# Bounding the number of row gathers in flight per buffer on the Pool queue, with a table of running arrival counts to wait on

A Trainium2 kernel in raw Bass, reviewed for correctness before it was run.

## The reference

~~~python
import numpy as np
import jax
import jax.numpy as jnp
def _softmax(x, axis=-1):
    return jax.nn.softmax(x, axis=axis)
def _gelu(x):
    return jax.nn.gelu(x, approximate=True)
def _silu(x):
    return jax.nn.silu(x)
def _sigmoid(x):
    return jax.nn.sigmoid(x)
def _layernorm(x, axis=-1, eps=1e-05):
    m = jnp.mean(x, axis=axis, keepdims=True)
    v = jnp.var(x, axis=axis, keepdims=True)
    return (x - m) / jnp.sqrt(v + eps)
def _scatter_add(tgt, idx, src, axis=0):
    return tgt.at[idx].add(src)
def _segment_sum(src, seg, n):
    return jax.ops.segment_sum(src, seg, n)
kernel_name = 'mk_rec_standalone_d1_rec_r8_12985b'
def setup_inputs(seed: int=0):
    np.random.seed(seed)
    _w = jnp.asarray
    def _rec_inputs():
        import jax
        import jax.numpy as jnp
        _rk = jax.random.key(seed)
        r_ids = jax.random.randint(jax.random.fold_in(_rk, 1), (512, 32, 20), 0, 12500, jnp.int32)
        r_lengths = jax.random.randint(jax.random.fold_in(_rk, 2), (512, 32), 0, 21, jnp.int32)
        return (r_ids, r_lengths)
    r_ids, r_lengths = _rec_inputs()
    def _L0_rec_setup():
        import jax, jax.numpy as jnp
        import numpy as np
        B, F, V, L, E = (512, 32, 12500, 20, 64)
        key = jax.random.key(seed)
        k1, k2, k3 = jax.random.split(key, 3)
        ids = jax.random.randint(k1, (B, F, L), 0, V, dtype=jnp.int64)
        lengths = jax.random.randint(k2, (B, F), 0, L + 1, dtype=jnp.int64)
        tables = jax.random.normal(k3, (F, V, E), dtype=jnp.float32) * 0.02
        return {'ids': ids, 'lengths': lengths, 'tables': tables}
    _L0_rec_all = _L0_rec_setup()
    _L0_rec_in = {k: v for k, v in _L0_rec_all.items() if k in ('tables',)}
    del _L0_rec_all
    return {'r_ids': r_ids, 'r_lengths': r_lengths, 'L0_rec_tables': _L0_rec_in['tables']}
def reference(r_ids, r_lengths, L0_rec_tables):
    import jax
    import jax.numpy as jnp
    def _L0_rec_ref(ids, lengths, tables):
        import jax, jax.numpy as jnp
        import numpy as np
        B, F, V, L, E = (512, 32, 12500, 20, 64)
        F_, V_, E_ = tables.shape
        Bq, _, L_ = ids.shape
        flat = tables.reshape(F_ * V_, E_)
        offs = jnp.arange(F_, dtype=ids.dtype)[None, :, None] * V_
        emb = flat[ids + offs]
        mask = (jnp.arange(L_) < lengths[..., None]).astype(emb.dtype)
        pooled = jnp.einsum('bfle,bfl->bfe', emb, mask)
        out = pooled.reshape(Bq, F_ * E_)
        return jnp.nan_to_num(out)
    y = _L0_rec_ref(r_ids, r_lengths, L0_rec_tables)
    return y
_drawn_inputs = setup_inputs
def setup_inputs(seed=0):
    import zlib
    import numpy as np
    out = dict(_drawn_inputs(seed))
    spreads = {}
    factors = {}
    for name, (base, spread) in spreads.items():
        noise = np.random.default_rng([zlib.crc32(name.encode()), seed]).standard_normal(out[name].shape)
        drawn = base * np.exp(spread * noise) if base else spread * noise
        out[name] = jnp.asarray(drawn.astype(out[name].dtype))
    for name, factor in factors.items():
        out[name] = (out[name] * factor).astype(out[name].dtype)
    return out
~~~

## The kernel before

This version passed the check below.

~~~python
from contextlib import ExitStack
import concourse.bass as bass
from concourse import mybir
P = 128
M = 18
TRIO = 3
GROUP = 2 * TRIO
SETS = 2
PARTS = 3
CHUNKS = 7
PER_CHUNK = 6
PAIRS = PER_CHUNK // 2
AHEAD = 2
BUFFERS = 8
SLOTS = BUFFERS // 2
PUT_AT = 0
PARTED_AT = {0: 9, 1: 13, 2: 17, 3: 21, 4: 25, 5: 29}
PARTED_BY_VECTOR = {12: 6}
ADDS = (0, 5, 8, 13), (2, 6, 11)
FIRST_ADD = 2, 8
DEPTHS_AT = CHUNKS
LOOKUPS_AT = {CHUNKS + 1: (1, 5), CHUNKS + 3: (5, 10), CHUNKS + 5: (10, 14), 2 * CHUNKS + 1: (14, M)}
READ_FIRST, READ_SECOND, CLEAN = 1, CHUNKS + 1, CHUNKS + 3
SKIP = 1 << 22
DMA_SCRATCH = 15 * 1024
FMAX = 3.4028234663852886e38
MAGIC = 12582912.0
BYTE_UNIT = 2.0 ** -6
UPPER = 256.0
ALU = mybir.AluOpType
ACT = mybir.ActivationFunctionType
F32 = mybir.dt.float32
F16 = mybir.dt.float16
BF16 = mybir.dt.bfloat16
F8 = mybir.dt.float8e3
I16 = mybir.dt.int16
I32 = mybir.dt.int32
U8 = mybir.dt.uint8
AX_X = mybir.AxisListType.X
def geometry(B, V):
    J = -(-V // P)
    HALF = B // 2
    return J, HALF, 1 + CHUNKS * PER_CHUNK
def build_embedding_bag(nc, ids, lengths, tables, lookup_ids, lookup_lengths, lookup_place, ramps, triangle,
                        out_counted, out_gathered):
    B, F, L = ids.shape
    _, V, E = tables.shape
    J, HALF, GROUPS = geometry(B, V)
    G = F - M
    BLOCKS = B // P
    TILES = BLOCKS * G
    RANKS = TILES * P
    RECORD = L + 1
    WIDE = J * TRIO
    ROOM = -(-WIDE // 4) * 4
    JC = J // CHUNKS
    CE = JC * E
    HALVES = M * 2
    N = HALVES * GROUPS
    P_COLUMNS = GROUPS + 1
    LAST = GROUPS - 1
    EVICTIONS = 1 + CHUNKS * PAIRS
    LAST_BAGS = HALF - LAST * GROUP
    LAST_WORDS = LAST_BAGS // 2
    BODIES = TILES // BUFFERS
    STAGES = 2 * CHUNKS
    assert TILES % BUFFERS == 0 and BUFFERS % 2 == 0 and BODIES > 1
    assert J % CHUNKS == 0 and GROUPS * GROUP >= HALF and PER_CHUNK % 2 == 0 and CHUNKS * PER_CHUNK == LAST
    assert STAGES % AHEAD == 0 and P_COLUMNS % 2 == 0 and L < 32 and LAST_BAGS == 4 and 2 * EVICTIONS % SETS == 0
    assert TRIO * L <= 64 and WIDE <= 512 and HALF == 2 * P and 2 * PARTS * E <= 512
    assert (M - 1) * V + J * P <= F * V and F * V + SKIP < 1 << 24
    table_rows = tables.rearrange("f v e -> (f v) e")
    sorted_records = nc.dram_tensor("sorted_records", (RANKS, RECORD), I32, kind="Internal").ap()
    counted_bags = out_counted.rearrange("(h b) n -> h b n", h=2)
    counted_rows = counted_bags[:, 0:LAST * GROUP].rearrange("h (g x s) n -> g s h x n", x=2, s=TRIO)
    STORES = 2 * TRIO + LAST_WORDS
    added_at = {}
    for f in range(M):
        for stage in ADDS[f % 2]:
            if (f, stage) >= FIRST_ADD and len(added_at) < TILES:
                added_at[f, stage] = len(added_at)
    LEFT = len(added_at)
    with ExitStack() as ctx:
        def sb(name, shape, dt):
            return ctx.enter_context(nc.sbuf_tensor(name, shape, dt))
        def psum(name, shape, dt):
            return ctx.enter_context(nc.psum_tensor(name, shape, dt))
        def sem(name):
            return ctx.enter_context(nc.semaphore(name))
        count_words = [sb(f"counts{h}", [P, J * HALF // 4], I32) for h in range(2)]
        words = [w[:].bitcast(I16).rearrange("p (j w) -> p j w", w=HALF // 2) for w in count_words]
        counts = [w[:].bitcast(F8).rearrange("p (j w x) -> p j w x", w=HALF // 2, x=2) for w in count_words]
        table = sb("table", [P, PARTS, J * E], F32)
        onehot_p = sb("onehot_p", [P, AHEAD, PAIRS + 1, P, 2], BF16)
        onehot_j = sb("onehot_j", [P, AHEAD, PER_CHUNK + 1, ROOM], BF16)
        ramp = sb("ramp", [P, 2 * P + ROOM], F16)
        place = sb("place", [P, 2], F32)
        worth = sb("worth", [P, 2], F16)
        after_lower = sb("after_lower", [P, 1], F32)
        back_a_slot = sb("back_a_slot", [P, 1], F32)
        lane = sb("lane", [P, 1], I32)
        minus_eye = sb("minus_eye", [P, P], BF16)
        p_of = sb("p_of", [P, HALVES, P_COLUMNS], F16)
        j_of = sb("j_of", [P, N], F16)
        pooled = sb("pooled", [P, BLOCKS * E], F32)
        pooled_rows = pooled[:].rearrange("p (h x e) -> p h x e", h=2, x=2)
        row_now = sb("row_now", [P, BUFFERS, RECORD], I32)
        rows = sb("rows", [P, BUFFERS, L * E], F32)
        zeros = sb("zeros", [P, L * E], F32)
        records = sb("records", [P, TILES, RECORD], I32)
        gathered = sb("gathered", [P, BUFFERS * E], F32)
        place_now = sb("place_now", [P, BUFFERS], I32)
        rank = sb("rank", [P, TILES], I32)
        depth = sb("depth", [P, TILES], I32)
        arrival = sb("arrival", [P, TILES], I32)
        is_nan = sb("is_nan", [P, max(BLOCKS, SLOTS) * E], U8)
        FIRST_HALVES = slice(0, 2)
        def columns(halves):
            return slice(halves.start * GROUPS, halves.stop * GROUPS)
        lookups = rows[:].rearrange("p s n -> p (s n)")
        look_id, look_len = (lookups[:, k * N:(k + 1) * N].bitcast(I32) for k in range(2))
        work_a, work_b = (lookups[:, k * N:(k + 1) * N] for k in range(2, 4))
        scratch = [table[:, part, (CHUNKS - 3) * CE:] for part in (1, 2)]
        at = [0, 0]
        def piece(n, dt=I32, where=0):
            at[where] += n
            v = scratch[where][:, at[where] - n:at[where]]
            return v if dt == F32 else v.bitcast(dt)
        id_tile = piece(TILES * L, where=1).rearrange("p (k n) -> p k n", k=BLOCKS)
        len_tile = piece(TILES, where=1)
        lens = piece(TILES, F32, where=1)
        first_row = piece(G * L, where=1).rearrange("p (f l) -> p f l", l=L)
        position = piece(G * L, F32, where=1).rearrange("p (f l) -> p f l", l=L)
        masked_words = piece(G * L, where=1)
        masked, spots = (x.rearrange("p (f l) -> p f l", l=L) for x in (masked_words.bitcast(F32), masked_words))
        value = piece(L + 1)
        last_rank = piece(TILES)
        length = piece(TILES, F32)
        has = piece((L + 1) * TILES, F32)
        until = piece((L + 1) * TILES, F32)
        before = piece(L + 1, F32)
        shift = piece(L + 1, F32)
        below = piece(L + 1, F32)
        rank_f, depth_f, arrival_f = (piece(TILES, F32, where=1) for _ in range(3))
        halves = piece(P + L + 1, F16, where=1)
        tri, has_sum, before_h = halves[:, 0:2 * P], halves[:, 2 * P:2 * P + L + 1], halves[:, 2 * P + L + 1:2 * (P + L + 1)]
        pairs = [psum(f"pairs{s}", [P, 2, 512], F32) for s in range(SETS)]
        rest = psum("rest", [P, 2, 512], F32)
        sums = [psum(f"sums{h}", [P, 512], F32) for h in range(2)]
        ramps_in = sem("ramps_in")
        first_lookups_in = sem("first_lookups_in")
        other_lookups_in = sem("other_lookups_in")
        lookups_weighed = sem("lookups_weighed")
        weighing_step = sem("weighing_step")
        rows_step = sem("rows_step")
        ranks_ready = sem("ranks_ready")
        lookups_read = sem("lookups_read")
        gather_ids_in = sem("gather_ids_in")
        triangle_in = sem("triangle_in")
        iotas_done = sem("iotas_done")
        prepared = sem("prepared")
        zeros_ready = sem("zeros_ready")
        table_in = [sem(f"table_in{c}") for c in range(CHUNKS)]
        rest_done = sem("rest_done")
        eye_ready = sem("eye_ready")
        rest_begun = sem("rest_begun")
        chunk_copied = sem("chunk_copied")
        rest_ready = sem("rest_ready")
        middle_ready = sem("middle_ready")
        low_ready = sem("low_ready")
        low_saved = sem("low_saved")
        parts_ready = sem("parts_ready")
        table_used = sem("table_used")
        onehots_ready = sem("onehots_ready")
        counted = sem("counted")
        counts_saved = sem("counts_saved")
        products_begun = sem("products_begun")
        sums_done = sem("sums_done")
        sums_read = sem("sums_read")
        pooled_scaled = sem("pooled_scaled")
        clean_step = sem("clean_step")
        pooled_ready = sem("pooled_ready")
        pooled_stored = sem("pooled_stored")
        lengths_in = sem("lengths_in")
        length_counts = sem("length_counts")
        ranked = sem("ranked")
        records_ready = sem("records_ready")
        records_out = sem("records_out")
        depths_ready = sem("depths_ready")
        buffer_ready = [sem(f"buffer_ready{k}") for k in range(BUFFERS)]
        rows_in = [sem(f"rows_in{k}") for k in range(BUFFERS)]
        fill_begun = sem("fill_begun")
        added = sem("added")
        gathered_ready = sem("gathered_ready")
        gathered_stored = [sem(f"gathered_stored{x}") for x in range(2)]
        def group(f, h, c, i):
            return f * (2 * GROUPS) + c * PER_CHUNK + (h * GROUPS + i + 1)
        def eviction(f, h, c, q):
            return f * (2 * EVICTIONS) + c * PAIRS + (h * EVICTIONS + q + 1)
        def eviction_at(stage, q):
            return eviction(stage // STAGES, stage // CHUNKS % 2, stage % CHUNKS, q)
        def slot(h, c, q):
            return (h * CHUNKS + c) * PAIRS + q
        by_vector = sorted(PARTED_BY_VECTOR.values())
        begun_in = {u: c for c, u in PARTED_AT.items()}
        PARTED = len(PARTED_AT)
        def parted(f, c):
            return f * PARTED + sorted(PARTED_AT).index(c) + 1
        def halves_of(c):
            return [slice(c * CE + x * CE // 2, c * CE + (x + 1) * CE // 2) for x in range(2)]
        def both_halves(part, c):
            return table[:, part, c * CE:(c + 1) * CE].rearrange("p (x n) -> p x n", x=2)
        def upper_halves(part):
            return table[:, part, :].bitcast(BF16).rearrange("p (n x) -> p n x", x=2)[:, :, 1]
        def lookup_group(c, i):
            return LAST if i < 0 else c * PER_CHUNK + i
        def onehot_set(h, c, i):
            return h % AHEAD if i < 0 else (h * CHUNKS + c) % AHEAD
        def buffer_p(i):
            return (0, 0) if i < 0 else (1 + i // 2, i % 2)
        def pair(h, c, q):
            return pairs[(h * EVICTIONS + c * PAIRS + q + 1) % SETS]
        def sorted_tile(t):
            return TILES - 1 - t // 2 if t % 2 == 0 else t // 2
        def column(t):
            return t % BUFFERS * BODIES + t // BUFFERS
        def known(n, below):
            return isinstance(n, int) and n < below
        block = ctx.enter_context(nc.Block())
        @block.sync
        def _(sp):
            first, other = columns(FIRST_HALVES), columns(slice(2, HALVES))
            sp.dma_start(place[:], lookup_place).then_inc(ramps_in, 16)
            sp.dma_start(look_id[:, first], lookup_ids[:, first]).then_inc(first_lookups_in, 16)
            sp.dma_start(look_len[:, first], lookup_lengths[:, first]).then_inc(first_lookups_in, 16)
            sp.dma_start(ramp[:, 0:2 * P + WIDE], ramps).then_inc(ramps_in, 16)
            def load(f, c):
                src = table_rows[f * V:f * V + J * P, :].rearrange("(p j) e -> p (j e)", j=J)
                sp.dma_start(table[:, 0, c * CE:(c + 1) * CE], src[:, c * CE:(c + 1) * CE]).then_inc(table_in[c], 16)
            def reload(f, c):
                if c < CHUNKS - 1:
                    sp.wait_ge(table_used, (f - 1) * (CHUNKS - 1) + c + 1)
                else:
                    sp.wait_ge(sums_done, 2 * f)
                load(f, c)
            def store(f):
                sp.wait_ge(pooled_ready, f + 1)
                for s in range(TRIO):
                    for h in range(2):
                        sp.dma_start(counted_rows[:, s, h, :, f * E:(f + 1) * E],
                                     pooled_rows[s:LAST * TRIO:TRIO, h]).then_inc(pooled_stored, 16)
                for w, there in enumerate((slice(LAST * GROUP, HALF, 3), slice(LAST * GROUP + 1, HALF - 1))):
                    sp.dma_start(counted_bags[:, there, f * E:(f + 1) * E],
                                 pooled_rows[LAST * TRIO + w:LAST * TRIO + w + 1]).then_inc(pooled_stored, 16)
            def fill_zeros(t):
                sp.dma_start(rows[:, t % BUFFERS, :], zeros[:]).then_inc(buffer_ready[t % BUFFERS], 16)
            def fill_records(t):
                s = sorted_tile(t)
                sp.dma_start(row_now[:, t % BUFFERS, :],
                             sorted_records[s * P:(s + 1) * P, :]).then_inc(buffer_ready[t % BUFFERS], 16)
            def refill(t):
                if t < TILES:
                    sp.wait_ge(added, t - BUFFERS + 1)
                    fill_zeros(t)
                    fill_records(t)
            for c in range(CHUNKS):
                load(0, c)
                if c == 2:
                    sp.dma_start(look_id[:, other], lookup_ids[:, other]).then_inc(other_lookups_in, 16)
                    sp.dma_start(look_len[:, other], lookup_lengths[:, other]).then_inc(other_lookups_in, 16)
            sp.wait_ge(zeros_ready, 1)
            sp.wait_ge(lookups_read, 1)
            for t in range(BUFFERS):
                fill_zeros(t)
            for f in range(1, M):
                for stage in range(STAGES):
                    if (f, stage) in added_at:
                        refill(added_at[f, stage] + BUFFERS)
                    if stage < CHUNKS:
                        reload(f, stage)
                    if (f, stage) == (1, CHUNKS):
                        sp.wait_ge(records_out, 16 * TILES)
                        for t in range(BUFFERS):
                            fill_records(t)
                    if stage == CLEAN + 1:
                        store(f - 1)
            for t in range(LEFT, TILES):
                refill(t + BUFFERS)
            store(M - 1)
            sp.wait_ge(pooled_stored, 16 * STORES * M)
        @block.gpsimd
        def _(pool):
            for out, pattern, base, by in (
                (value, [[1, L + 1]], 0, 0),
                (first_row, [[V, G], [0, L]], M * V, 0),
                (spots, [[0, G], [1, L]], 0, 0),
                (records[:, :, L], [[P, TILES]], 0, 1),
                (lane[:], [[1, 1]], 0, 1),
            ) + tuple(
                (last_rank[:, column(k):column(k) + BODIES],
                 [[(sorted_tile(k + BUFFERS) - sorted_tile(k)) * P, BODIES]], sorted_tile(k) * P + P - 1, 0)
                for k in range(BUFFERS)
            ):
                nc.gpsimd.iota(out, pattern=pattern, base=base, channel_multiplier=by).then_inc(iotas_done, 1)
            last_row = pool.to_reg(F * V - 1)
            def weigh_lookups():
                moved = 2 * L - 0.5
                pool.wait_ge(iotas_done, 5 + BUFFERS)
                nc.gpsimd.tensor_scalar(worth[:, 0:1], lane[:], 63.5, UPPER - 1, ALU.is_gt, ALU.mult).then_inc(weighing_step, 1)
                nc.gpsimd.tensor_scalar(worth[:, 1:2], lane[:], moved, UPPER - 1, ALU.is_gt, ALU.mult).then_inc(weighing_step, 1)
                nc.gpsimd.tensor_scalar(back_a_slot[:], lane[:], moved, -1.0, ALU.is_gt, ALU.mult).then_inc(weighing_step, 1)
                nc.gpsimd.tensor_scalar(after_lower[:], lane[:], 63.5, 1.0, ALU.is_gt, ALU.mult).then_inc(weighing_step, 1)
                pool.wait_ge(weighing_step, 4)
                nc.gpsimd.tensor_tensor(back_a_slot[:], back_a_slot[:], after_lower[:], ALU.add).then_inc(lookups_weighed, 1)
                nc.gpsimd.tensor_scalar(worth[:], worth[:], 1.0, 1.0, ALU.add, ALU.mult).then_inc(lookups_weighed, 1)
            def rows_of_block(k):
                idx = records[:, k * G:(k + 1) * G, 0:L]
                of_bag = lens[:, k * G:(k + 1) * G].unsqueeze(2).to_broadcast([P, G, L])
                if k:
                    pool.wait_ge(records_ready, k)
                nc.gpsimd.tensor_tensor(masked, position, of_bag, ALU.subtract).then_inc(rows_step, 1)
                nc.gpsimd.tensor_tensor(idx, id_tile[:, k, :].rearrange("p (f l) -> p f l", l=L), first_row,
                                        ALU.add).then_inc(rows_step, 1)
                pool.wait_ge(rows_step, 3 * k + 4)
                nc.gpsimd.tensor_scalar(spots, masked, 0.0, float(SKIP), ALU.is_ge, ALU.mult).then_inc(rows_step, 1)
                pool.wait_ge(rows_step, 3 * k + 5)
                nc.gpsimd.tensor_tensor(idx, idx, spots, ALU.add).then_inc(records_ready, 1)
            weigh_lookups()
            nc.gpsimd.memset(zeros[:], 0.0).then_inc(zeros_ready, 1)
            pool.wait_ge(lengths_in, 16)
            nc.gpsimd.tensor_copy(lens, len_tile).then_inc(rows_step, 1)
            nc.gpsimd.tensor_copy(position, spots).then_inc(rows_step, 1)
            pool.wait_ge(gather_ids_in, 16)
            pool.wait_ge(rows_step, 2)
            for k in range(BLOCKS):
                rows_of_block(k)
            pool.wait_ge(ranks_ready, 1)
            for k in range(BLOCKS):
                pool.wait_ge(records_ready, k + 1)
                for t in range(k * G, (k + 1) * G):
                    nc.gpsimd.indirect_dma_start(
                        out=sorted_records, out_offset=bass.IndirectOffsetOnAxis(ap=rank[:, t:t + 1], axis=0),
                        in_=records[:, t, :], in_offset=None).then_inc(records_out, 16)
            pool.wait_ge(depths_ready, 1)
            def gather(b, k):
                pool.wait_ge(buffer_ready[k], b * 32 + 32)
                pool.sem_inc(fill_begun, 1)
                n = pool.value_load(depth[0:1, bass.ds(b + column(k), 1)], min_val=1, max_val=L)
                with ExitStack() as deeper:
                    for l in range(L):
                        if l:
                            deeper.enter_context(pool.If(n > l))
                        nc.gpsimd.indirect_dma_start(
                            out=rows[:, k, l * E:(l + 1) * E], out_offset=None, in_=table_rows,
                            in_offset=bass.IndirectOffsetOnAxis(ap=row_now[:, k, l:l + 1], axis=0),
                            bounds_check=last_row, oob_is_err=False).then_inc(rows_in[k], 16)
            def put(b, x):
                pool.wait_ge(gathered_ready, b * 2 + (x + 1))
                pool.sem_inc(fill_begun, 1)
                for k in range(x * SLOTS, (x + 1) * SLOTS):
                    nc.gpsimd.indirect_dma_start(
                        out=out_gathered, out_offset=bass.IndirectOffsetOnAxis(ap=place_now[:, k:k + 1], axis=0),
                        in_=gathered[:, k * E:(k + 1) * E], in_offset=None).then_inc(gathered_stored[x], 16)
            def body(b, first):
                for k in range(BUFFERS):
                    if not first and k % SLOTS == PUT_AT:
                        put(b - 1, k // SLOTS)
                    gather(b, k)
            body(0, True)
            with pool.Fori(1, BODIES) as b:
                body(b, False)
            for x in range(2):
                put(BODIES - 1, x)
                pool.wait_ge(gathered_stored[x], 16 * SLOTS * BODIES)
        @block.scalar
        def _(act):
            act.dma_start(len_tile.rearrange("p (k f) -> p k f", k=BLOCKS),
                          lengths[:, M:F].rearrange("(k p) f -> p k f", p=P)).then_inc(lengths_in, 16)
            act.dma_start(tri, triangle).then_inc(triangle_in, 16)
            act.dma_start(id_tile, ids[:, M:F, :].rearrange("(k p) f l -> p k (f l)", p=P)).then_inc(gather_ids_in, 16)
            def save_counts(f, h, c, q):
                act.wait_ge(counted, eviction(f, h, c, q) + 1)
                if q < 0:
                    dst = words[h][:, :, LAST * TRIO:LAST * TRIO + LAST_WORDS]
                    src = pair(h, c, q)[:, 0, 0:WIDE].rearrange("p (j b) -> p j b", b=TRIO)[:, :, 0:LAST_WORDS]
                else:
                    g = lookup_group(c, 2 * q)
                    dst = words[h][:, :, g * TRIO:(g + 2) * TRIO].rearrange("p j (t b) -> p j t b", t=2)
                    src = pair(h, c, q)[:, :, 0:WIDE].rearrange("p t (j b) -> p j t b", b=TRIO)
                nc.scalar.activation(dst, src, ACT.Copy).then_inc(counts_saved, 1)
            def copy_chunk(f, c):
                if f == 0 and c == min(PARTED_AT):
                    act.wait_ge(rest_begun, 1)
                elif parted(f, c) > 1:
                    act.wait_ge(low_saved, parted(f, c) - 1)
                act.wait_ge(table_in[c], f * 16 + 16)
                nc.scalar.activation(rest[:, :, 0:CE // 2], both_halves(0, c), ACT.Copy).then_inc(chunk_copied, 1)
            def save_middle(f, c):
                act.wait_ge(rest_ready, parted(f, c))
                nc.scalar.activation(both_halves(1, c), rest[:, :, 0:CE // 2], ACT.Copy).then_inc(middle_ready, 1)
            def save_low(f, c):
                act.wait_ge(low_ready, parted(f, c))
                nc.scalar.activation(both_halves(2, c), rest[:, :, 0:CE // 2], ACT.Copy).then_inc(low_saved, 1)
            for f in range(M):
                for h in range(2):
                    save_counts(f, h, 0, -1)
                    for c in range(CHUNKS):
                        for q in range(PAIRS):
                            save_counts(f, h, c, q)
                            u = slot(h, c, q)
                            if u - 2 in begun_in:
                                save_low(f, begun_in[u - 2])
                            if u - 1 in begun_in:
                                save_middle(f, begun_in[u - 1])
                            if u in begun_in:
                                copy_chunk(f, begun_in[u])
        @block.tensor
        def _(pe):
            def count(f, h, c, q):
                n = eviction(f, h, c, q)
                free = n - (SETS - 2 if h == 0 and c == 0 and q < 1 else SETS - 1)
                if not known(free, 1):
                    pe.wait_ge(counts_saved, free)
                for x in range(1 if q < 0 else 2):
                    i = -1 if q < 0 else 2 * q + x
                    pe.wait_ge(onehots_ready, group(f, h, c, i) + 1)
                    s = onehot_set(h, c, i)
                    k, side = buffer_p(i)
                    last = nc.tensor.matmul(pair(h, c, q)[:, x, 0:WIDE], onehot_p[:, s, k, :, side],
                                            onehot_j[:, s, i + 1, 0:WIDE], start=True, stop=True)
                last.then_inc(counted, 1)
            parts = table[:].bitcast(BF16).rearrange("p t (j e x) -> p t j e x", e=E, x=2)
            def multiply(h, j0, j1):
                for j in range(j0, j1):
                    for k in range(HALF // P):
                        last = nc.tensor.matmul(sums[h][:, k * PARTS * E:(k + 1) * PARTS * E],
                                                counts[h][:, j, :, k], parts[:, :, j, :, 1],
                                                start=(j == 0 and k == 0), stop=(j == J - 1), skip_group_check=True)
                if j1 == J:
                    last.then_inc(sums_done, 1)
                elif h == 1 and j1 % JC == 0:
                    last.then_inc(table_used, 1)
            def begin_rest():
                pe.wait_ge(eye_ready, 1)
                pe.wait_ge(ramps_in, 32)
                for x in range(2):
                    last = nc.tensor.matmul(rest[:, x, :], minus_eye[:], ramp[:, 0:512], start=True, stop=True)
                last.then_inc(rest_begun, 1)
            def take_away(part, c, done):
                for x, half in enumerate(halves_of(c)):
                    last = nc.tensor.matmul(rest[:, x, 0:CE // 2], minus_eye[:], upper_halves(part)[:, half],
                                            start=False, stop=True, skip_group_check=True)
                last.then_inc(done, 1)
            def part_table(f, u):
                if u - 2 in begun_in:
                    pe.wait_ge(middle_ready, parted(f, begun_in[u - 2]))
                    take_away(1, begun_in[u - 2], low_ready)
                if u - 1 in begun_in:
                    pe.wait_ge(chunk_copied, parted(f, begun_in[u - 1]))
                    take_away(0, begun_in[u - 1], rest_ready)
            def phase(f, h, with_counts=True, with_products=True):
                if with_counts:
                    count(f, h, 0, -1)
                if with_products:
                    pe.wait_ge(counts_saved, eviction(f, h, 0, -1))
                    free = 2 * f + (h - 1)
                    if not known(free, 1):
                        pe.wait_ge(sums_read, free)
                    pe.sem_inc(products_begun, 1)
                for c in range(CHUNKS):
                    for q in range(PAIRS):
                        if with_counts:
                            count(f, h, c, q)
                        if with_products:
                            if h == 1 and q == 0:
                                if c in PARTED_AT:
                                    pe.wait_ge(low_saved, parted(f, c))
                                else:
                                    pe.wait_ge(parts_ready, f * (CHUNKS - PARTED) + by_vector.index(c) + 1)
                                pe.sem_inc(products_begun, 1)
                            multiply(1 - h, c * JC + q * JC // PAIRS, c * JC + (q + 1) * JC // PAIRS)
                        if with_counts:
                            part_table(f, slot(h, c, q))
            def rank_lengths():
                pe.wait_ge(triangle_in, 16)
                pe.wait_ge(length_counts, 1)
                nc.tensor.matmul(sums[0][:, 0:L + 1], tri[:, 0:P], has_sum, start=True, stop=False)
                nc.tensor.matmul(sums[0][:, 0:L + 1], tri[:, P:2 * P], before_h, start=False, stop=True)
                nc.tensor.matmul(sums[1][:, 0:L + 1], tri[:, P:2 * P], before_h, start=True, stop=True).then_inc(ranked, 1)
            rank_lengths()
            begin_rest()
            phase(0, 0, with_products=False)
            phase(0, 1)
            with pe.Fori(1, M) as f:
                for h in range(2):
                    phase(f, h)
            phase(M, 0, with_counts=False)
        @block.vector
        def _(dve):
            done = [0]
            def step(ins):
                done[0] += 1
                ins.then_inc(prepared, 1)
                dve.wait_ge(prepared, done[0])
            def by_value(x):
                return x.rearrange("p (v t) -> p v t", t=TILES)
            def over_tiles(x):
                return x.unsqueeze(2).to_broadcast([P, L + 1, TILES])
            def count_lengths():
                step(nc.vector.tensor_scalar(length, len_tile, 0.0, float(L), ALU.max, ALU.min))
                step(nc.vector.tensor_tensor(by_value(has), length.unsqueeze(1).to_broadcast([P, L + 1, TILES]),
                                             over_tiles(value), ALU.is_equal))
                step(nc.vector.tensor_tensor_scan(until, has, has, 0.0, ALU.add, ALU.max))
                ends = by_value(until)[:, :, TILES - 1]
                nc.vector.memset(before[:, 0:1], 0.0)
                step(nc.vector.tensor_copy(before[:, 1:L + 1], ends[:, 0:L]))
                nc.vector.tensor_copy(before_h, before)
                nc.vector.tensor_tensor(has_sum, ends, before, ALU.subtract).then_inc(length_counts, 1)
            def rank_bags():
                dve.wait_ge(ranked, 1)
                step(nc.vector.scalar_tensor_tensor(out=shift, in0=sums[0][:, 0:L + 1], scalar=-1.0, in1=before,
                                                    op0=ALU.add, op1=ALU.subtract))
                nc.vector.tensor_copy(below, sums[1][:, 0:L + 1])
                step(nc.vector.tensor_tensor(by_value(until), by_value(until), over_tiles(shift), ALU.add))
                step(nc.vector.tensor_tensor(until, until, has, ALU.mult))
                step(nc.vector.tensor_reduce(out=rank_f, in_=until.rearrange("p (v t) -> p t v", t=TILES),
                                             axis=AX_X, op=ALU.add))
                nc.vector.tensor_copy(rank[:], rank_f).then_inc(ranks_ready, 1)
            def find_depths():
                fits = has[:, 0:TILES * L].rearrange("p (t l) -> p t l", l=L)
                step(nc.vector.tensor_tensor(fits, below[:, 1:L + 1].unsqueeze(1).to_broadcast([P, TILES, L]),
                                             last_rank.unsqueeze(2).to_broadcast([P, TILES, L]), ALU.is_le))
                step(nc.vector.tensor_reduce(out=depth_f, in_=fits, axis=AX_X, op=ALU.add))
                step(nc.vector.tensor_scalar(depth_f, depth_f, 1.0, None, ALU.max))
                for k in range(BUFFERS):
                    mine = slice(column(k), column(k) + BODIES)
                    nc.vector.tensor_tensor_scan(arrival_f[:, mine], depth_f[:, mine], depth_f[:, mine], 0.0, ALU.add, ALU.max)
                step(nc.vector.tensor_copy(depth[:], depth_f))
                step(nc.vector.tensor_scalar(arrival[:], arrival_f, 16.0, None, ALU.mult))
                dve.sem_inc(depths_ready, 1)
            def columns_of_lookups(halves):
                part = columns(halves)
                a, b = work_a[:, part], work_b[:, part]
                step(nc.vector.tensor_scalar(a, look_id[:, part], 1.0 / J, 0.5 / J - 0.5, ALU.mult, ALU.add))
                step(nc.vector.tensor_scalar(b, a, MAGIC, MAGIC, ALU.add, ALU.subtract))
                nc.vector.tensor_copy(p_of[:, halves, 0:GROUPS], b.rearrange("p (h g) -> p h g", g=GROUPS))
                step(nc.vector.scalar_tensor_tensor(out=a, in0=b, scalar=-float(J), in1=look_id[:, part],
                                                    op0=ALU.mult, op1=ALU.add))
                step(nc.vector.tensor_scalar(b, a, float(TRIO), place[:, 1:2], ALU.mult, ALU.add))
                step(nc.vector.scalar_tensor_tensor(out=j_of[:, part], in0=look_len[:, part], scalar=place[:, 0:1], in1=b,
                                                    op0=ALU.is_gt, op1=ALU.mult))
                last = j_of[:, part].rearrange("p (h g) -> p h g", g=GROUPS)[:, :, LAST]
                step(nc.vector.tensor_scalar(last, last, back_a_slot[:], None, ALU.add))
            def negate_eye():
                dve.wait_ge(ramps_in, 32)
                nc.vector.tensor_scalar(minus_eye[:], ramp_twice[:, :, 0], lane[:], -1.0, ALU.is_equal,
                                        ALU.mult).then_inc(eye_ready, 1)
            def prepare(stage):
                if stage == DEPTHS_AT:
                    dve.wait_ge(records_ready, BLOCKS)
                    find_depths()
                if stage in LOOKUPS_AT:
                    begin, end = LOOKUPS_AT[stage]
                    if begin == 1:
                        dve.wait_ge(other_lookups_in, 32)
                    columns_of_lookups(slice(2 * begin, 2 * end))
                    if end == M:
                        dve.sem_inc(lookups_read, 1)
            ramp_twice = ramp[:, 0:2 * P].rearrange("p (n x) -> p n x", x=2)
            def single(f, h):
                if f:
                    dve.wait_ge(counted, eviction(f - 1, h, 0, -1) + 1)
                n = (2 * f + h) * GROUPS + LAST
                s = onehot_set(h, 0, -1)
                nc.vector.tensor_scalar(onehot_p[:, s, 0, :, 0], ramp_twice[:, :, 0], p_of[:, 2 * f + h, LAST:LAST + 1], None,
                                        ALU.is_equal)
                nc.vector.tensor_scalar(onehot_j[:, s, 0, :], ramp[:, 2 * P:], j_of[:, n:n + 1], worth[:, 1:2],
                                        ALU.is_equal, ALU.mult).then_inc(onehots_ready, 1)
            def onehots(f, h, c, i):
                n = (2 * f + h) * GROUPS + lookup_group(c, i)
                s = onehot_set(h, c, i)
                if i % 2 == 0:
                    stage = f * STAGES + h * CHUNKS + c
                    if stage >= AHEAD:
                        dve.wait_ge(counted, eviction_at(stage - AHEAD, i // 2) + 1)
                    g = lookup_group(c, i)
                    nc.vector.tensor_tensor(onehot_p[:, s, 1 + i // 2, :, :], ramp_twice,
                                            p_of[:, 2 * f + h, g:g + 2].unsqueeze(1).to_broadcast([P, P, 2]), ALU.is_equal)
                nc.vector.tensor_scalar(onehot_j[:, s, i + 1, :], ramp[:, 2 * P:], j_of[:, n:n + 1], worth[:, 0:1],
                                        ALU.is_equal, ALU.mult).then_inc(onehots_ready, 1)
            cuts = [0]
            def cut_rest(f, c):
                sl = slice(c * CE, (c + 1) * CE)
                dve.wait_ge(table_in[c], f * 16 + 16)
                nc.vector.tensor_tensor(table[:, 1, sl], table[:, 0, sl], upper_halves(0)[:, sl],
                                        ALU.subtract).then_inc(rest_done, 1)
                cuts[0] += 1
            def cut_low(f, c):
                sl = slice(c * CE, (c + 1) * CE)
                dve.wait_ge(rest_done, cuts[0])
                nc.vector.tensor_tensor(table[:, 2, sl], table[:, 1, sl], upper_halves(1)[:, sl],
                                        ALU.subtract).then_inc(parts_ready, 1)
            cleaned = [0]
            def nan_to_num(x):
                w = x.shape[1]
                cleaned[0] += 2
                nc.vector.tensor_tensor(is_nan[:, 0:w], x, x, ALU.not_equal).then_inc(clean_step, 1)
                nc.vector.tensor_scalar(x, x, FMAX, -FMAX, ALU.min, ALU.max).then_inc(clean_step, 1)
                dve.wait_ge(clean_step, cleaned[0])
                return nc.vector.copy_predicated(x, is_nan[:, 0:w], zeros[:, 0:1].to_broadcast([P, w]))
            def read_sums(f, h):
                dve.wait_ge(sums_done, 2 * f + h + 1)
                if h == 0 and f:
                    dve.wait_ge(pooled_stored, f * 16 * STORES)
                nc.vector.tensor_reduce(
                    out=pooled[:, 2 * h * E:2 * (h + 1) * E].rearrange("p (k e) -> p k e", e=E),
                    in_=sums[h][:, 0:2 * PARTS * E].rearrange("p (k t e) -> p k e t", t=PARTS, e=E),
                    axis=AX_X, op=ALU.add).then_inc(sums_read, 1)
            def clean_pooled(f):
                dve.wait_ge(sums_read, 2 * f + 3)
                nc.vector.tensor_scalar(pooled[:], pooled[:], 1.0 / BYTE_UNIT, None, ALU.mult).then_inc(pooled_scaled, 1)
                dve.wait_ge(pooled_scaled, f + 1)
                nan_to_num(pooled[:]).then_inc(pooled_ready, 1)
            def add_rows(t):
                b, k = t // BUFFERS, t % BUFFERS
                if b and k % SLOTS == 0:
                    dve.wait_ge(gathered_stored[k // SLOTS], 16 * SLOTS * b)
                rows_then = dve.value_load(arrival[0:1, column(t):column(t) + 1], min_val=16, max_val=16 * L * BODIES)
                dve.wait_ge(rows_in[k], rows_then)
                nc.vector.tensor_reduce(out=gathered[:, k * E:(k + 1) * E],
                                        in_=rows[:, k, :].rearrange("p (l e) -> p e l", e=E),
                                        axis=AX_X, op=ALU.add)
                nc.vector.tensor_copy(place_now[:, k:k + 1], row_now[:, k, L:L + 1]).then_inc(added, 1)
                if (t + 1) % SLOTS == 0:
                    dve.wait_ge(added, t + 1)
                    x = k // SLOTS
                    nan_to_num(gathered[:, x * SLOTS * E:(x + 1) * SLOTS * E]).then_inc(gathered_ready, 1)
            def chunk(f, h, c):
                stage = h * CHUNKS + c
                if c == 0:
                    single(f, h)
                for i in range(PER_CHUNK):
                    onehots(f, h, c, i)
                    if stage in PARTED_BY_VECTOR and i == 1:
                        cut_rest(f, PARTED_BY_VECTOR[stage])
                    if stage in PARTED_BY_VECTOR and i == 4:
                        cut_low(f, PARTED_BY_VECTOR[stage])
                if f and stage == READ_FIRST:
                    read_sums(f - 1, 0)
                if f and stage == READ_SECOND:
                    read_sums(f - 1, 1)
                if f and stage == CLEAN:
                    clean_pooled(f - 1)
                if (f, stage) in added_at:
                    add_rows(added_at[f, stage])
            nc.vector.memset(ramp[:, 2 * P + WIDE:], 0.0)
            dve.sem_inc(sums_read, 1)
            dve.wait_ge(iotas_done, 5 + BUFFERS)
            dve.wait_ge(lengths_in, 16)
            count_lengths()
            negate_eye()
            dve.wait_ge(lookups_weighed, 2)
            dve.wait_ge(first_lookups_in, 32)
            columns_of_lookups(FIRST_HALVES)
            rank_bags()
            dve.wait_ge(zeros_ready, 1)
            for f in range(M):
                for h in range(2):
                    for c in range(CHUNKS):
                        chunk(f, h, c)
                        prepare(f * STAGES + h * CHUNKS + c)
            for t in range(LEFT, TILES):
                add_rows(t)
            for h in range(2):
                read_sums(M - 1, h)
            clean_pooled(M - 1)
def kernel(r_ids, r_lengths, L0_rec_tables):
    import numpy as np
    import concourse.bacc as bacc
    from concourse.bass_utils import run_bass_kernel_spmd
    ids, lengths, tables = (np.ascontiguousarray(a) for a in (r_ids, r_lengths, L0_rec_tables))
    B, F, L = ids.shape
    _, V, E = tables.shape
    J, HALF, GROUPS = geometry(B, V)
    TILES = B // P * (F - M)
    def by_group(a):
        padded = np.zeros((2, GROUPS * GROUP, M, L), a.dtype)
        padded[:, :HALF] = a.reshape(2, HALF, M, L)
        there = np.zeros((2, 64, M, 2, GROUPS), a.dtype)
        there[:, :TRIO * L] = padded.reshape(2, GROUPS, 2, TRIO, M, L).transpose(2, 3, 5, 4, 0, 1).reshape(
            2, TRIO * L, M, 2, GROUPS)
        return there.reshape(P, M * 2 * GROUPS)
    place = np.zeros((2, 64, 2), np.float32)
    place[:, :, 0] = 1 << 20
    place[:, :TRIO * L, 0] = np.arange(TRIO * L) % L
    place[:, :TRIO * L, 1] = 1 + np.arange(TRIO * L) // L
    ramps = np.concatenate([np.arange(2 * P) // 2, 1 + np.arange(J * TRIO)]).astype(np.float16)
    arrays = {
        "ids": ids,
        "lengths": lengths,
        "tables": tables,
        "lookup_ids": by_group(ids[:, :M]),
        "lookup_lengths": by_group(np.broadcast_to(lengths[:, :M, None], (B, M, L))),
        "lookup_place": place.reshape(P, 2),
        "ramps": np.tile(ramps, (P, 1)),
        "triangle": np.concatenate([np.triu(np.ones((P, P)), 1), np.ones((P, P))], axis=1).astype(np.float16),
    }
    nc = bacc.Bacc("TRN2", target_bir_lowering=False, num_devices=1, dynamic_dma_scratch_size=DMA_SCRATCH)
    args = [nc.dram_tensor(n, a.shape, mybir.dt.from_np(a.dtype), kind="ExternalInput").ap()
            for n, a in arrays.items()]
    args.append(nc.dram_tensor("out_counted", (B, M * E), F32, kind="ExternalOutput").ap())
    args.append(nc.dram_tensor("out_gathered", (TILES * P, E), F32, kind="ExternalOutput").ap())
    build_embedding_bag(nc, *args)
    got = run_bass_kernel_spmd(nc, [arrays], core_ids=[0]).results[0]
    tiles = got["out_gathered"].reshape(B // P, F - M, P, E).transpose(0, 2, 1, 3).reshape(B, (F - M) * E)
    return np.concatenate([got["out_counted"], tiles], axis=1)
~~~

## The change

The change keeps the Pool engine from queuing up to twenty indirect row gathers for one buffer at once. From the fourth gather of a tile on, Pool waits until an earlier gather of that tile has been counted on `rows_in[k]`, so that about `UNDER_WAY` gathers per buffer stay outstanding. The Vector engine supplies the base of that count in `arrived`, which is sixteen times the gathers issued to the buffer by its earlier tiles. Pool loads it into a register next to the depth.

~~~diff
--- before.py
+++ after.py
@@ -13,8 +13,9 @@
 AHEAD = 2
 BUFFERS = 8
 SLOTS = BUFFERS // 2
 PUT_AT = 0
+UNDER_WAY = 3
 PARTED_AT = {0: 9, 1: 13, 2: 17, 3: 21, 4: 25, 5: 29}
 PARTED_BY_VECTOR = {12: 6}
 ADDS = (0, 5, 8, 13), (2, 6, 11)
 FIRST_ADD = 2, 8
@@ -112,8 +113,9 @@
         place_now = sb("place_now", [P, BUFFERS], I32)
         rank = sb("rank", [P, TILES], I32)
         depth = sb("depth", [P, TILES], I32)
         arrival = sb("arrival", [P, TILES], I32)
+        arrived = sb("arrived", [P, TILES], I32)
         is_nan = sb("is_nan", [P, max(BLOCKS, SLOTS) * E], U8)
         FIRST_HALVES = slice(0, 2)
         def columns(halves):
             return slice(halves.start * GROUPS, halves.stop * GROUPS)
@@ -140,9 +142,9 @@
         until = piece((L + 1) * TILES, F32)
         before = piece(L + 1, F32)
         shift = piece(L + 1, F32)
         below = piece(L + 1, F32)
-        rank_f, depth_f, arrival_f = (piece(TILES, F32, where=1) for _ in range(3))
+        rank_f, depth_f, arrival_f, arrived_f = (piece(TILES, F32, where=1) for _ in range(4))
         halves = piece(P + L + 1, F16, where=1)
         tri, has_sum, before_h = halves[:, 0:2 * P], halves[:, 2 * P:2 * P + L + 1], halves[:, 2 * P + L + 1:2 * (P + L + 1)]
         pairs = [psum(f"pairs{s}", [P, 2, 512], F32) for s in range(SETS)]
         rest = psum("rest", [P, 2, 512], F32)
@@ -345,12 +347,16 @@
             def gather(b, k):
                 pool.wait_ge(buffer_ready[k], b * 32 + 32)
                 pool.sem_inc(fill_begun, 1)
                 n = pool.value_load(depth[0:1, bass.ds(b + column(k), 1)], min_val=1, max_val=L)
+                before_tile = pool.value_load(arrived[0:1, bass.ds(b + column(k), 1)], min_val=0, max_val=16 * L * BODIES)
                 with ExitStack() as deeper:
                     for l in range(L):
                         if l:
                             deeper.enter_context(pool.If(n > l))
+                        if l >= UNDER_WAY:
+                            pool.wait_ge(rows_in[k], before_tile + 16 * (l - UNDER_WAY + 1))
+                            pool.sem_inc(fill_begun, 1)
                         nc.gpsimd.indirect_dma_start(
                             out=rows[:, k, l * E:(l + 1) * E], out_offset=None, in_=table_rows,
                             in_offset=bass.IndirectOffsetOnAxis(ap=row_now[:, k, l:l + 1], axis=0),
                             bounds_check=last_row, oob_is_err=False).then_inc(rows_in[k], 16)
@@ -535,8 +541,10 @@
                 for k in range(BUFFERS):
                     mine = slice(column(k), column(k) + BODIES)
                     nc.vector.tensor_tensor_scan(arrival_f[:, mine], depth_f[:, mine], depth_f[:, mine], 0.0, ALU.add, ALU.max)
                 step(nc.vector.tensor_copy(depth[:], depth_f))
+                step(nc.vector.tensor_tensor(arrived_f, arrival_f, depth_f, ALU.subtract))
+                step(nc.vector.tensor_scalar(arrived[:], arrived_f, 16.0, None, ALU.mult))
                 step(nc.vector.tensor_scalar(arrival[:], arrival_f, 16.0, None, ALU.mult))
                 dve.sem_inc(depths_ready, 1)
             def columns_of_lookups(halves):
                 part = columns(halves)
~~~

## The check

The check is the build for the chip, then a run in the instruction-level simulator with its race detector on. The run must end, and the outputs must be finite and agree with the reference within bounds. The ways it can end:

A. it passes
B. a data race: two accesses to the same memory (SBUF, PSUM or DRAM) that nothing orders, a PSUM bank conflict among them
C. a semaphore race: a wait that different increments can meet, or an increment or clear that is not ordered with a wait and can change what the wait sees
D. deadlock or hang: instructions wait on each other for ever, whether the build finds the cycle, the simulator stops, or the run times out
E. NaN or inf turns up in an output or on the way
F. wrong values: finite, but they differ from the reference by more than the check allows
G. a read of memory that was never written or still holds another tile's data, or an access out of bounds
H. the build refuses the kernel: no space, an operand or instruction that the hardware rules do not allow, or a check of the builder such as low-precision accumulation
I. the chip stops the program with an error

## The review, before the run

**Semaphore `rows_in[k]` (highest risk).** Each gather of a tile ends with `.then_inc(rows_in[k], 16)`. Before the change, the only waiter was `dve.wait_ge(rows_in[k], rows_then)`. Its threshold is the full total issued to that buffer so far, so the order in which the gathers finish cannot matter.

The new wait is `pool.wait_ge(rows_in[k], before_tile + 16 * (l - UNDER_WAY + 1))`. Take b = 0, depth 20 and l = 3. Gathers 0, 1 and 2 have been issued with nothing between them. They can bring the semaphore to 48, and the wait asks for 16. Gather 0, 1 or 2 can meet it, or a mixture of their per-engine increments.

At l = 4 the threshold is 32 and gathers 0 to 3 are issued, with up to 64 possible. The wait at l = 3 has not established which one finished. Every later l repeats this with 32 units of surplus.

The Trainium skill's page "DMA: Bandwidth & Descriptors" says that two in-flight DMAs sharing one semaphore can satisfy an intermediate threshold through the later one's early completions. It also says that being on one queue does not order them.

For throttling the ambiguity is harmless to the data, because gather l writes its own columns `rows[:, k, l * E:(l + 1) * E]`. A race detector that judges semaphores still sees a wait that different increments can meet.

The rest of the kernel avoids this form:
- `table_in[c]` is one semaphore per chunk.
- `buffer_ready[k]` is waited on only at `b * 32 + 32`, the full pair.
- `gathered_stored[x]` is waited on at `16 * SLOTS * b`, all that has been issued.
- `records_out` is waited on at `16 * TILES`.

The new wait is the first on a DMA semaphore at a partial total. It could survive only if the detector treats completions on the Pool queue as ordered.

**Counts and deadlock.** TILES = 56 and BODIES = 7. The scan gives the inclusive sum of depths per buffer, so `arrival_f - depth_f` is the exclusive sum, starting at 0. Before gather l, the issued total is `before_tile + 16*l`, which exceeds the threshold by 32. The wait always ends. The largest `arrived` is 16·20·6 = 1920, below `max_val` of 2240.

**`fill_begun`.** It gains at most 56·17 = 952 increments, only Pool raises it, and nothing waits on it. Safe.

**`arrived`.** The Vector engine writes it under `step(...)`, then runs `dve.sem_inc(depths_ready, 1)`. Pool runs `pool.wait_ge(depths_ready, 1)` before any `value_load`. Ordered. The eight scans are followed by the completed step on `depth` before `arrival_f` is read, the same pattern as the passing version.

**Scratch layout.** Scratch 1 holds 3·896 = 2688 words. The pieces now end at word 2445. `arrived_f` takes 2240–2295 and `halves` moves to 2296–2444, all in chunk 6. The Vector engine overwrites that region at stage 12, after `find_depths` at stage 7. The PE reads of `tri` are covered by `dve.wait_ge(ranked, 1)`. No overlap and no new race.

**SBUF.** The buffers total about 201 KB per partition. The skill's page "SBUF — State Buffer" gives 224 KiB active, and subtracting the 15 KiB scratch leaves about 214 KB. The extra 224 bytes fit.

**Build.** Register-valued waits exist already (`b * 32 + 32`, `rows_then`). An added constant inside nested `If` blocks needs one temporary register. No new operand form appears.

**Numerics and uninitialised reads.** All 56 columns of `arrived` are written. The values are small integers, exact in fp32. The zero fill, bounds check and reductions are untouched.

The place that deserves the least trust is the partial wait on `rows_in[k]` with three gathers outstanding.

A 0.27, B 0.03, C 0.61, D 0.03, E 0.005, F 0.01, G 0.01, H 0.03, I 0.005

Forecast: C

## The result

The version failed with a semaphore race.

~~~text
SemaphoreRace: Pool (I-893) waits for semaphore $154 rows_in0 >= 16, which can be met by Pool (I-881) (incremented it to 16) and also by Pool (I-887) (incremented it to 48): on hardware the wait may pass after either.
~~~

## The repair

A later version passed the same check. Against the failing version:

~~~diff
--- before.py
+++ after.py
@@ -14,7 +14,8 @@
 BUFFERS = 8
 SLOTS = BUFFERS // 2
 PUT_AT = 0
-UNDER_WAY = 3
+def turn(l):
+    return (l + 1) // 2 % 2
 PARTED_AT = {0: 9, 1: 13, 2: 17, 3: 21, 4: 25, 5: 29}
 PARTED_BY_VECTOR = {12: 6}
 ADDS = (0, 5, 8, 13), (2, 6, 11)
@@ -68,7 +69,7 @@
     assert TILES % BUFFERS == 0 and BUFFERS % 2 == 0 and BODIES > 1
     assert J % CHUNKS == 0 and GROUPS * GROUP >= HALF and PER_CHUNK % 2 == 0 and CHUNKS * PER_CHUNK == LAST
     assert STAGES % AHEAD == 0 and P_COLUMNS % 2 == 0 and L < 32 and LAST_BAGS == 4 and 2 * EVICTIONS % SETS == 0
-    assert TRIO * L <= 64 and WIDE <= 512 and HALF == 2 * P and 2 * PARTS * E <= 512
+    assert L % 4 == 0 and TRIO * L <= 64 and WIDE <= 512 and HALF == 2 * P and 2 * PARTS * E <= 512
     assert (M - 1) * V + J * P <= F * V and F * V + SKIP < 1 << 24
     table_rows = tables.rearrange("f v e -> (f v) e")
     sorted_records = nc.dram_tensor("sorted_records", (RANKS, RECORD), I32, kind="Internal").ap()
@@ -113,8 +114,7 @@
         place_now = sb("place_now", [P, BUFFERS], I32)
         rank = sb("rank", [P, TILES], I32)
         depth = sb("depth", [P, TILES], I32)
-        arrival = sb("arrival", [P, TILES], I32)
-        arrived = sb("arrived", [P, TILES], I32)
+        arrived, arrival = (sb(name, [P, 2, TILES], I32) for name in ("arrived", "arrival"))
         is_nan = sb("is_nan", [P, max(BLOCKS, SLOTS) * E], U8)
         FIRST_HALVES = slice(0, 2)
         def columns(halves):
@@ -143,7 +143,9 @@
         before = piece(L + 1, F32)
         shift = piece(L + 1, F32)
         below = piece(L + 1, F32)
-        rank_f, depth_f, arrival_f, arrived_f = (piece(TILES, F32, where=1) for _ in range(4))
+        rank_f, depth_f = (piece(TILES, F32, where=1) for _ in range(2))
+        runs_f = until[:, 4 * TILES:(4 + L // 4) * TILES].rearrange("p (t q) -> p t q", t=TILES)
+        turn_f, arrival_f = (until[:, 2 * x * TILES:2 * (x + 1) * TILES].rearrange("p (x t) -> p x t", x=2) for x in range(2))
         halves = piece(P + L + 1, F16, where=1)
         tri, has_sum, before_h = halves[:, 0:2 * P], halves[:, 2 * P:2 * P + L + 1], halves[:, 2 * P + L + 1:2 * (P + L + 1)]
         pairs = [psum(f"pairs{s}", [P, 2, 512], F32) for s in range(SETS)]
@@ -189,8 +191,9 @@
         records_ready = sem("records_ready")
         records_out = sem("records_out")
         depths_ready = sem("depths_ready")
+        scanned = sem("scanned")
         buffer_ready = [sem(f"buffer_ready{k}") for k in range(BUFFERS)]
-        rows_in = [sem(f"rows_in{k}") for k in range(BUFFERS)]
+        rows_in = [[sem(f"rows_in{k}_{x}") for x in range(2)] for k in range(BUFFERS)]
         fill_begun = sem("fill_begun")
         added = sem("added")
         gathered_ready = sem("gathered_ready")
@@ -347,19 +350,21 @@
             def gather(b, k):
                 pool.wait_ge(buffer_ready[k], b * 32 + 32)
                 pool.sem_inc(fill_begun, 1)
-                n = pool.value_load(depth[0:1, bass.ds(b + column(k), 1)], min_val=1, max_val=L)
-                before_tile = pool.value_load(arrived[0:1, bass.ds(b + column(k), 1)], min_val=0, max_val=16 * L * BODIES)
+                n = pool.value_load(depth[0:1, bass.ds(b + column(k), 1)], min_val=2, max_val=L)
+                landed = [pool.value_load(arrived[0:1, x, bass.ds(b + column(k), 1)], min_val=0, max_val=16 * L * BODIES)
+                          for x in range(2)]
                 with ExitStack() as deeper:
                     for l in range(L):
-                        if l:
+                        if l > 1:
                             deeper.enter_context(pool.If(n > l))
-                        if l >= UNDER_WAY:
-                            pool.wait_ge(rows_in[k], before_tile + 16 * (l - UNDER_WAY + 1))
+                        x = turn(l)
+                        if l % 2 and l > 1:
+                            pool.wait_ge(rows_in[k][x], landed[x] + 16 * sum(turn(i) == x for i in range(l)))
                             pool.sem_inc(fill_begun, 1)
                         nc.gpsimd.indirect_dma_start(
                             out=rows[:, k, l * E:(l + 1) * E], out_offset=None, in_=table_rows,
                             in_offset=bass.IndirectOffsetOnAxis(ap=row_now[:, k, l:l + 1], axis=0),
-                            bounds_check=last_row, oob_is_err=False).then_inc(rows_in[k], 16)
+                            bounds_check=last_row, oob_is_err=False).then_inc(rows_in[k][x], 16)
             def put(b, x):
                 pool.wait_ge(gathered_ready, b * 2 + (x + 1))
                 pool.sem_inc(fill_begun, 1)
@@ -537,13 +542,21 @@
                 step(nc.vector.tensor_tensor(fits, below[:, 1:L + 1].unsqueeze(1).to_broadcast([P, TILES, L]),
                                              last_rank.unsqueeze(2).to_broadcast([P, TILES, L]), ALU.is_le))
                 step(nc.vector.tensor_reduce(out=depth_f, in_=fits, axis=AX_X, op=ALU.add))
-                step(nc.vector.tensor_scalar(depth_f, depth_f, 1.0, None, ALU.max))
+                step(nc.vector.tensor_reduce(out=runs_f, in_=fits.rearrange("p t (q x) -> p t q x", x=4)[:, :, :, 1:3],
+                                             axis=AX_X, op=ALU.add))
+                step(nc.vector.tensor_reduce(out=turn_f[:, 1, :], in_=runs_f, axis=AX_X, op=ALU.add))
+                step(nc.vector.tensor_scalar(depth_f, depth_f, 2.0, None, ALU.max))
+                step(nc.vector.tensor_scalar(turn_f[:, 1, :], turn_f[:, 1, :], 1.0, None, ALU.max))
+                step(nc.vector.tensor_copy(depth[:], depth_f))
+                step(nc.vector.tensor_tensor(turn_f[:, 0, :], depth_f, turn_f[:, 1, :], ALU.subtract))
                 for k in range(BUFFERS):
                     mine = slice(column(k), column(k) + BODIES)
-                    nc.vector.tensor_tensor_scan(arrival_f[:, mine], depth_f[:, mine], depth_f[:, mine], 0.0, ALU.add, ALU.max)
-                step(nc.vector.tensor_copy(depth[:], depth_f))
-                step(nc.vector.tensor_tensor(arrived_f, arrival_f, depth_f, ALU.subtract))
-                step(nc.vector.tensor_scalar(arrived[:], arrived_f, 16.0, None, ALU.mult))
+                    for x in range(2):
+                        nc.vector.tensor_tensor_scan(arrival_f[:, x, mine], turn_f[:, x, mine], turn_f[:, x, mine], 0.0,
+                                                     ALU.add, ALU.max).then_inc(scanned, 1)
+                dve.wait_ge(scanned, 2 * BUFFERS)
+                step(nc.vector.tensor_tensor(turn_f, arrival_f, turn_f, ALU.subtract))
+                step(nc.vector.tensor_scalar(arrived[:], turn_f, 16.0, None, ALU.mult))
                 step(nc.vector.tensor_scalar(arrival[:], arrival_f, 16.0, None, ALU.mult))
                 dve.sem_inc(depths_ready, 1)
             def columns_of_lookups(halves):
@@ -633,8 +646,10 @@
                 b, k = t // BUFFERS, t % BUFFERS
                 if b and k % SLOTS == 0:
                     dve.wait_ge(gathered_stored[k // SLOTS], 16 * SLOTS * b)
-                rows_then = dve.value_load(arrival[0:1, column(t):column(t) + 1], min_val=16, max_val=16 * L * BODIES)
-                dve.wait_ge(rows_in[k], rows_then)
+                rows_then = [dve.value_load(arrival[0:1, x, column(t):column(t) + 1], min_val=16, max_val=16 * L * BODIES)
+                             for x in range(2)]
+                for x in range(2):
+                    dve.wait_ge(rows_in[k][x], rows_then[x])
                 nc.vector.tensor_reduce(out=gathered[:, k * E:(k + 1) * E],
                                         in_=rows[:, k, :].rearrange("p (l e) -> p e l", e=E),
                                         axis=AX_X, op=ALU.add)
~~~

## Which parts matter

Each of these was run through the same check:

- only the part of the repair at lines 71 to 117 (from `assert TRIO * L <= 64 and WIDE <= 512 and HALF == 2 * P and 2 * PARTS `) of the failing version: was refused by the build ("IndexError: For AP AP { tensor: Py(0x7f9175db2fc0), offset: Int(0), ap: BoxedI64Pairs([[112, 128], [56, 2], [1, 56]]), const_val: None, runtime_checks: RuntimeChecks(None), dep_tracking_offset: None }, index DynSlice(start=7, size=1, step=1), with start_max=7, for dimension 1 is out of range [0, 2). This range may be overly conservative - you can refine it with nc.s_assert_within/ge/le() /   line 292, in build_embedding_bag: @block.gpsimd /   line 374, in _: body(0, True)")
- the repair without its part at lines 71 to 117 (from `assert TRIO * L <= 64 and WIDE <= 512 and HALF == 2 * P and 2 * PARTS `) of the failing version: was refused by the build ("IndexError: too many indices for AP: access pattern is 2-dimensional, but 3 were indexed /   line 297, in build_embedding_bag: @block.gpsimd /   line 381, in _: body(0, True)")

## Why

The cause is the pair of one semaphore per buffer, `.then_inc(rows_in[k], 16)` on every gather, and a wait on part of its total: `pool.wait_ge(rows_in[k], before_tile + 16 * (l - UNDER_WAY + 1))`.

The message gives a threshold of 16 on `rows_in0`. `before_tile` is a multiple of 16 that is zero only for b = 0, since every depth is at least 1. With `UNDER_WAY = 3`, the added term is 16 at l = 3 and larger afterwards. The wait reported is therefore the one before gather l = 3 of the first tile in buffer 0.

Gathers 0, 1 and 2 have been issued by then with no wait between them. Together they raise the semaphore by 48. The wait asks for 16, so whichever gather lands first can release it. The tool names I-881, which took the value to 16, and I-887, which took it to 48. The printed text does not say which gather I-887 is, or why no increment to 32 is named.

The form repeats. Before each later gather l, the issued total is `before_tile + 16*l`, always 32 above the threshold. The message names this one wait and none of the later ones.

The repair gives each buffer two semaphores, `rows_in[k][x]` with `x = turn(l)`. The turns for l = 0 to 8 are 0, 1, 1, 0, 0, 1, 1, 0, 0. Pool waits only at odd l above 1, for `landed[x] + 16 * sum(turn(i) == x for i in range(l))`:
- At l = 3 it waits on semaphore 0 for 16, and only gather 0 has raised it in this tile.
- At l = 5 it waits on semaphore 1 for 32, from gathers 1 and 2.
- At l = 7 it waits on semaphore 0 for 48, from gathers 0, 3 and 4.

Every threshold is now everything issued so far on that semaphore. The value cannot be reached until all of those gathers have landed, in whatever order they finish. The other semaphore's gathers may still be in flight. This removes the ambiguity and does more than quiet the checker: the wait now proves that named gathers are complete. After gather 4 is issued, gathers 1 to 4 may be outstanding, so the bound is four.

The supporting lines supply the per-semaphore totals. `turn_f`, `arrived` and `arrival` become two rows each, and the reduction over `[:, :, :, 1:3]` counts the l with turn 1, which is why `L % 4 == 0` is asserted. Raising the depth to at least 2 gives each semaphore at least one gather per tile, which matches `min_val=16` in `add_rows`. The Vector engine must wait on both semaphores, because each now carries only part of the tile.

`scanned` follows from the reordering: the `depth` copy that used to stand between the scans and the read of `arrival_f` has moved ahead of them. Placing the float pieces inside `until` is storage. Neither bears on the reported race. `fill_begun` has nothing to do with it either.

The two partial runs do not separate cure from support. Each was refused with an index error because `arrived` was declared with one rank and indexed with another. They show only that the declaration and its uses must change together. That the semaphore split and full-total waits are the cure rests on the message, the counts and the passing repair.

## On a chip

Wrong data should not follow: each gather fills its own columns, and the Vector engine still waits for the full total, so the code points only to a weaker throttle. The Trainium skill's page "DMA: Bandwidth & Descriptors" says each of the 16 engines posts its own +1, so if one engine lags, fifteen increments from each of 19 gathers give 285, above the 272 asked at l = 19, and all twenty could be issued with none complete. This rests on that page and the arithmetic; it was not run on a chip.

## The review in hindsight

The review forecast C and named the cause. The deciding step was putting numbers to the first new wait: three gathers "can bring the semaphore to 48, and the wait asks for 16. Gather 0, 1 or 2 can meet it". The tool printed the same 16 and 48.

The comparison with the kernel's other DMA waits also carried weight. It found that each asks for everything issued, so the new wait was "the first on a DMA semaphore at a partial total". The scratch and SBUF counts closed the competing suspicions, and none of those surfaced.

One thing was left short. The review said the ambiguity is "harmless to the data", which the code supports, but it did not ask whether the throttle then holds its bound of about three. Its own remark about mixed per-engine increments leads to the answer: a lagging engine can let many more gathers go out unfinished.

## What to carry to other kernels

When a change adds a wait on a DMA semaphore, count what has been issued on that semaphore at that point and compare it with the threshold. If the threshold is smaller and the transfers counted toward it may be in flight together, different transfers can meet it, and the wait does not prove that any particular one of those in flight is complete, even on a single queue. One way to limit transfers in flight, used in the repair, is to alternate between semaphores and wait on each for its full issued total. A consumer that reads all the data must then be ordered after every one of those totals.
